# Pairwise bilinear field interactions of gathered embeddings feeding a three-layer MLP

A Trainium2 kernel in raw Bass, and a series of changes to it. Each change is traced through the code, then its result is given.

The batch of 2048 is processed in six tiles of 128 to 512 columns. For each tile Pool gathers embedding rows of 32 fields, two fields (a couple) at a time, into eight `rows` slots, using ids that SP loaded into `ids_sb`. The tensor engine transposes couples into three rotating `y_banks`, and the scalar engine copies them into 20 slots of `xt` plus four extra slots. In each of 124 steps the tensor engine multiplies by pair kernels, the vector engine multiplies the result with `xt` into `prod`, and strip matmuls sum the products into `accs`; field sums and dense inputs join them in a three-layer MLP. The scalar, vector and tensor engines walk one `PLAN`, and counting semaphores such as `gathered`, `y_full`, `act_read`, `y_read` and `fields_summed` order them.

## The inputs

The reference program's inputs, by name, type and shape:

~~~text
dense_ctx: float32 [2048, 16]
ids: int32 [2048, 32]
tbl_0: float32 [1000, 64]
tbl_1: float32 [125000, 64]
tbl_2: float32 [1250, 64]
tbl_3: float32 [12500, 64]
tbl_4: float32 [12500, 64]
tbl_5: float32 [1250, 64]
tbl_6: float32 [1000, 64]
tbl_7: float32 [1000, 64]
tbl_8: float32 [12500, 64]
tbl_9: float32 [12500, 64]
tbl_10: float32 [125000, 64]
tbl_11: float32 [12500, 64]
tbl_12: float32 [125000, 64]
tbl_13: float32 [12500, 64]
tbl_14: float32 [1250, 64]
tbl_15: float32 [1000, 64]
tbl_16: float32 [1250, 64]
tbl_17: float32 [1250, 64]
tbl_18: float32 [12500, 64]
tbl_19: float32 [1000, 64]
tbl_20: float32 [12500, 64]
tbl_21: float32 [1000, 64]
tbl_22: float32 [1000, 64]
tbl_23: float32 [1000, 64]
tbl_24: float32 [1000, 64]
tbl_25: float32 [1000, 64]
tbl_26: float32 [1250, 64]
tbl_27: float32 [1250, 64]
tbl_28: float32 [1000, 64]
tbl_29: float32 [1000, 64]
tbl_30: float32 [1000, 64]
tbl_31: float32 [1000, 64]
W_top1: float32 [544, 512]
b_top1: float32 [512]
W_top2: float32 [512, 256]
b_top2: float32 [256]
W_top3: float32 [256, 1]
L0_rec_kernels: float32 [496, 64, 64]
~~~

## The kernel

This version passes the check below.

~~~python
import concourse.bass as bass
from concourse import mybir
from contextlib import ExitStack
P = 128
BATCH, FIELDS, DIM = 2048, 32, 64
DENSE = 16
N1, N2 = 512, 256
COUPLES = FIELDS // 2
TILE = 512
WIDTHS = [128, 128, 256, 512, 512, 512]
TILES = len(WIDTHS)
GATHER_SLOTS = 8
XT_SLOTS = 20
FIRST_EXTRA = XT_SLOTS
EXTRAS = 4
Y_SLOTS = 3
GROUP_SLOTS = [4] * TILES
PROD_SLOTS = 8
SETS = COUPLES // 4
QUADRANTS = 4
STRIPS = 16
J1, J2 = N1 // P, N2 // P
K_CHUNKS = [2, 4, 8, 8, 8, 8, 8, 8, 8, 8, 8, 8, 8, 8, 8, 8, 6]
def steps_of_tile():
    steps = []
    for k in range(COUPLES):
        if k == COUPLES - 1:
            steps += [("inner", SETS - 1, n) for n in range(3)]
        steps += [("pair", k, m) for m in range(k - k % 2)]
        if k % 4 == 0 and k:
            steps += [("inner", k // 4 - 1, n) for n in range(3)]
    return steps
def inner_units(s, n):
    a, b, c, d, e, f, g, h = range(8 * s, 8 * s + 8)
    return [((a, (c, d)), (h, (e, f))),
            ((c, (b, d)), (f, (e, g))),
            ((g, (e, h)), (b, (a, d)))][n]
def units_of(step):
    kind, k, m = step
    if kind == "pair":
        return (2 * k, (2 * m, 2 * m + 1)), (2 * k + 1, (2 * m, 2 * m + 1))
    return inner_units(k, m)
STEPS = steps_of_tile()
N_STEPS = len(STEPS)
UNITS = 2 * N_STEPS
CHUNKS = -(-N_STEPS // (2 * STRIPS))
CHUNK_STEPS = 2 * STRIPS
PAIRS = FIELDS * (FIELDS - 1) // 2
assert sum(WIDTHS) == BATCH and 4 * UNITS // 2 >= PAIRS and sum(K_CHUNKS) == N_STEPS
def step_at(*step):
    return STEPS.index(step)
def k_chunk(d):
    c = 0
    while d >= sum(K_CHUNKS[:c + 1]):
        c += 1
    return c
def pack(t):
    return TILE // WIDTHS[t]
def groups(t):
    size = GROUP_SLOTS[t] * pack(t)
    return list(range(0, N_STEPS, size)) + [N_STEPS]
def group_number(t, d):
    return sum(len(groups(before)) - 1 for before in range(t)) + d // (GROUP_SLOTS[t] * pack(t))
def ends_chunk(t, g):
    end = groups(t)[g + 1]
    return end == N_STEPS or end % CHUNK_STEPS == 0
assert all(P % pack(t) == 0 and N_STEPS % pack(t) == 0 and CHUNK_STEPS % (GROUP_SLOTS[t] * pack(t)) == 0
           for t in range(TILES))
def unit_place(u):
    r = u % (QUADRANTS * STRIPS)
    return r % QUADRANTS, r // QUADRANTS
def last_step_of_couple(k):
    out = 0
    for d, (kind, a, b) in enumerate(STEPS):
        if kind == "pair" and k in (a, b) or kind == "inner" and a == k // 4:
            out = d
    return out
def first_step_of_couple(k):
    return min(d for d, (kind, a, _) in enumerate(STEPS) if kind == "pair" and a >= k)
def rowsets(t):
    return WIDTHS[t] // P
def first_block(t):
    return sum(WIDTHS[:t]) // P
PAUSED_TILES = 1
MLP_STEPS = (0, 8, 16, 24)
def per_visit(t):
    return 2 if pack(t) == 1 else 4
def ahead(t):
    return 6 if pack(t) == 1 else 8
def visits(t):
    if pack(t) == 1:
        return [(6, 8), (8, 20), (10, 36), (12, 56), (14, 72)]
    return [(8, 16), (12, 48)]
def visits_ahead(t):
    if pack(t) == 1:
        return [(0, 84), (2, 100), (4, 116)] if t > 1 else [(0, 112), (2, 116), (4, 120)]
    return [(0, 104), (4, 116)]
def first_tile_work():
    work = {d: [] for d in range(N_STEPS)}
    p = pack(0)
    for k in range(COUPLES):
        d = first_step_of_couple(k)
        d = d if k <= 8 else d - 3 if k < COUPLES - 1 else step_at("inner", SETS - 1, 0) - 9
        work[d // p * p].append(("couple", 0, k))
    for s, d in enumerate((first_step_of_couple(4), step_at("inner", 1, 0) - 6, step_at("inner", 2, 0) - 8,
                           step_at("inner", SETS - 1, 0) - 7)):
        work[d // p * p].append(("extra", 0, s))
    for k, d in visits_ahead(1):
        work[d // p * p].append(("couples", 1, k))
    work[100].append(("fields", 0, 0))
    return work
def later_tile_work(t):
    work = {d: [] for d in range(N_STEPS)}
    p = pack(t)
    for k, d in visits(t):
        work[d // p * p].append(("couples", t, k))
    work[visits(t)[-1][1] // p * p + 4].append(("fields", t, 0))
    if t + 1 < TILES:
        for k, d in visits_ahead(t + 1):
            work[d // p * p].append(("couples", t + 1, k))
    for d, what in zip(MLP_STEPS, (("mlp1", t - 1, 0), ("mlp1", t - 1, 1), ("mlp2", t - 1, 0), ("mlp3", t - 1, 0))):
        work[groups(t)[1] + d].append(what)
    work[0].append(("extra", t, 0))
    for s in range(1, SETS):
        work[(step_at("inner", s - 1, 2) + 10) // p * p].append(("extra", t, s))
    return work
def plan(t):
    work = first_tile_work() if t == 0 else later_tile_work(t)
    order = []
    for d in range(N_STEPS):
        order += work[d]
        order.append(("step", t, d))
        if d + 1 in groups(t):
            g = groups(t).index(d + 1) - 1
            if g > 0:
                order.append(("sum", t, g - 1))
            elif t > 0:
                order.append(("sum", t - 1, len(groups(t - 1)) - 2))
    if t == TILES - 1:
        order.append(("sum", t, len(groups(t)) - 2))
        order += [("mlp1", t, 0), ("mlp1", t, 1), ("mlp2", t, 0), ("mlp3", t, 0)]
    return order
PLAN = [what for t in range(TILES) for what in plan(t)]
Y_ORDER = [what for what in PLAN if what[0] not in ("sum", "extra") and (what[0] != "step" or what[2] % pack(what[1]) == 0)]
Y_USES = {what: u for u, what in enumerate(Y_ORDER)}
def runs_of(t):
    runs, d = [], 0
    while d < N_STEPS:
        (kind, k, m), n = STEPS[d], 1
        if d % pack(t) < pack(t) - 1 and kind == "pair" and STEPS[d + 1] == ("pair", k, m + 1):
            n = 1 + (slot_of(t, m + 1) == slot_of(t, m) + 1)
        runs.append((d, n))
        d += n
    return runs
def y_use(kind, t, n):
    return Y_USES[(kind, t, n // pack(t) * pack(t) if kind == "step" else n)]
def copy_use(t, k):
    for what in [("couple", t, k)] + [("couples", t, k - n) for n in range(per_visit(t))]:
        if what in Y_USES:
            return Y_USES[what]
def act_uses_through(u):
    return sum(what[0] != "step" for what in Y_ORDER[:u + 1])
def copied(t, k):
    return act_uses_through(copy_use(t, k))
GATHER_LEAD = 56
STEPS_BEFORE = {}
_steps = 0
for _what in PLAN:
    STEPS_BEFORE[_what] = _steps
    _steps += _what[0] == "step"
FULL_STEPS = [0]
for _t in range(TILES):
    for _d in range(N_STEPS):
        FULL_STEPS.append(FULL_STEPS[-1] + WIDTHS[_t] / TILE)
def steps_before_gather(t, k, i):
    what = Y_ORDER[copy_use(t, k)]
    goal = FULL_STEPS[STEPS_BEFORE[what]] - GATHER_LEAD + i + 2 * rowsets(t) * (k - what[2])
    return sum(done <= goal for done in FULL_STEPS) - 1 if goal > 0 else 0
def slot_of(t, k):
    return (COUPLES * t + k) % XT_SLOTS
def slots_of(t, step):
    kind, k, m = step
    if kind == "pair":
        return slot_of(t, m), slot_of(t, m)
    return [(slot_of(t, 4 * k + 1), slot_of(t, 4 * k + 2)),
            (FIRST_EXTRA, FIRST_EXTRA + 2), (FIRST_EXTRA + 1, FIRST_EXTRA + 3)][m]
def tower_program(nc, dense, ids, tables, pair_k, w1, w1z, b1, w2, b2, w3, out):
    f32, i32 = mybir.dt.float32, mybir.dt.int32
    ACT = mybir.ActivationFunctionType
    ALU = mybir.AluOpType
    with ExitStack() as ctx:
        def sb(name, shape, dt=f32):
            return ctx.enter_context(nc.sbuf_tensor(name, shape, dt))
        def bank(name, shape):
            return ctx.enter_context(nc.psum_tensor(name, shape, f32))
        def sem(name):
            return ctx.enter_context(nc.semaphore(name))
        kw = sb("kw", [P, N_STEPS, P])
        xt = sb("xt", [P, XT_SLOTS + EXTRAS, TILE])
        prod = sb("prod", [P, PROD_SLOTS, 2 * TILE])
        rows = sb("rows", [P, GATHER_SLOTS, TILE // P, 2, DIM])
        h_in = sb("h_in", [P, CHUNKS, TILE])
        z_rows = sb("z_rows", [P, TILE // P, 2, DIM])
        z_in = sb("z_in", [P, TILE])
        h1 = sb("h1", [P, J1, TILE])
        h2 = sb("h2", [P, J2, TILE])
        w1_sb = sb("w1_sb", [P, CHUNKS, N1])
        w1z_sb = sb("w1z_sb", [P, N1])
        w2_sb = sb("w2_sb", [P, J1, N2])
        w3_sb = sb("w3_sb", [P, J2])
        b1_sb = sb("b1_sb", [P, J1])
        b2_sb = sb("b2_sb", [P, J2])
        ids_sb = sb("ids_sb", [P, BATCH // P, FIELDS], i32)
        ident = sb("ident", [P, P])
        spare = sb("spare", [P, 2 * P])
        ones_strip = sb("ones_strip", [P, 62])
        y_banks = [bank(f"y{i}", [P, 2, TILE]) for i in range(Y_SLOTS)]
        accs = [bank(f"acc{i}", [P, TILE]) for i in range(2)]
        first_ids_loaded = sem("first_ids_loaded")
        ids_loaded = sem("ids_loaded")
        ident_zeroed = sem("ident_zeroed")
        strip_zeroed = sem("strip_zeroed")
        consts_made = sem("consts_made")
        z_rows_zeroed = sem("z_rows_zeroed")
        k_loaded = [sem(f"k_loaded{c}") for c in range(len(K_CHUNKS))]
        gathered = [sem(f"gathered{s}") for s in range(GATHER_SLOTS)]
        extra_made = sem("extra_made")
        y_full = sem("y_full")
        y_read = sem("y_read")
        act_read = sem("act_read")
        half_read = sem("half_read")
        summed = sem("summed")
        acc_read = sem("acc_read")
        paused = sem("paused")
        fields_summed = sem("fields_summed")
        fields_doubled = sem("fields_doubled")
        dense_loaded = sem("dense_loaded")
        small_loaded = sem("small_loaded")
        weights_loaded = sem("weights_loaded")
        out_stored = sem("out_stored")
        block = ctx.enter_context(nc.Block())
        def y_part(t, d, n=1):
            u, w, i = y_use("step", t, d), WIDTHS[t], d % pack(t)
            y = y_banks[u % Y_SLOTS][:, :, i * w:(i + n) * w]
            return y if n == 1 else y.rearrange("p h (s b) -> p s h b", s=n)
        def prod_part(t, d, n=1):
            w, i = WIDTHS[t], d % (GROUP_SLOTS[t] * pack(t))
            slot = PROD_SLOTS // 2 * (group_number(t, d) % 2) + i // pack(t)
            first = i % pack(t) * 2 * w
            part = prod[:, slot, first:first + 2 * n * w]
            return part.rearrange("p (h b) -> p h b", h=2) if n == 1 else part.rearrange("p (s h b) -> p s h b", s=n, h=2)
        def couples_part(u, t, count):
            w = WIDTHS[t]
            return y_banks[u % Y_SLOTS].rearrange("p h (c b) -> p (h c) b", b=w)[:, 0:count, :] if pack(t) > 1 else (
                y_banks[u % Y_SLOTS][:, 0:count, 0:w])
        def couple(t, k):
            return COUPLES * t + k
        def rows_in(n):
            return sum(16 * 2 * rowsets(m // COUPLES) for m in range(n % GATHER_SLOTS, n + 1, GATHER_SLOTS))
        @block.gpsimd
        def _(pool):
            pool.memset(ident[:], 0.0).then_inc(ident_zeroed, 1)
            pool.wait_ge(ident_zeroed, 1)
            pool.affine_select(out=ident[:], in_=ident[:], compare_op=ALU.not_equal, fill=1.0, base=0,
                               pattern=[[-1, P]], channel_multiplier=1).then_inc(consts_made, 1)
            pool.wait_ge(first_ids_loaded, 16)
            for t in range(TILES):
                if t == 1:
                    pool.wait_ge(ids_loaded, 16)
                for k in range(COUPLES):
                    n = couple(t, k)
                    s = n % GATHER_SLOTS
                    if n >= GATHER_SLOTS:
                        pool.wait_ge(y_full, copy_use(*divmod(n - GATHER_SLOTS, COUPLES)) + 1)
                        pool.wait_ge(fields_summed, n - GATHER_SLOTS + 1)
                    for h in range(2):
                        for c in range(rowsets(t)):
                            f = 2 * k + h
                            b = first_block(t) + c
                            steps = steps_before_gather(t, k, rowsets(t) * h + c) if t > 0 else 0
                            if steps > 0:
                                pool.wait_ge(y_read, steps)
                            elif t < PAUSED_TILES:
                                pauses = 2 * rowsets(t) * k + rowsets(t) * h + c
                                if pauses > 0:
                                    pool.wait_ge(paused, pauses)
                                pool.memset(spare[:], 0.0).then_inc(paused, 1)
                            pool.indirect_dma_start(
                                out=rows[:, s, c, h, :], out_offset=None, in_=tables[f],
                                in_offset=bass.IndirectOffsetOnAxis(ap=ids_sb[:, b, f:f + 1], axis=0)
                            ).then_inc(gathered[s], 16)
            for s in range(GATHER_SLOTS):
                pool.wait_ge(gathered[s], rows_in(COUPLES * TILES - GATHER_SLOTS + s))
        @block.sync
        def _(sp):
            sp.dma_start(ids_sb[:, 0:rowsets(0), :], ids[:, 0:rowsets(0), :]).then_inc(first_ids_loaded, 16)
            sp.dma_start(ids_sb[:, rowsets(0):, :], ids[:, rowsets(0):, :]).then_inc(ids_loaded, 16)
            first = 0
            for c, n in enumerate(K_CHUNKS):
                sp.dma_start(kw[:, first:first + n, :],
                             pair_k[:, first * P:(first + n) * P].rearrange("p (k e) -> p k e", e=P)
                             ).then_inc(k_loaded[c], 16)
                first += n
            sp.dma_start(b1_sb[:], b1).then_inc(small_loaded, 16)
            sp.dma_start(b2_sb[:], b2).then_inc(small_loaded, 16)
            sp.dma_start(w3_sb[:], w3).then_inc(small_loaded, 16)
            sp.dma_start(w1_sb[:], w1).then_inc(weights_loaded, 16)
            sp.dma_start(w1z_sb[:], w1z).then_inc(weights_loaded, 16)
            sp.dma_start(w2_sb[:], w2).then_inc(weights_loaded, 16)
            sp.wait_ge(z_rows_zeroed, 1)
            for t in range(TILES):
                if t > 0:
                    sp.wait_ge(y_full, y_use("fields", t - 1, 0) + 1)
                for half in range(2):
                    sp.dma_start(z_rows[:, 0:rowsets(t), half, FIELDS:FIELDS + DENSE],
                                 dense[:, first_block(t):first_block(t) + rowsets(t), :]).then_inc(dense_loaded, 16)
        @block.scalar
        def _(act):
            def copy_couples(t, k, count):
                u = copy_use(t, k)
                w = WIDTHS[t]
                act.wait_ge(y_full, u + 1)
                if couple(t, k) >= XT_SLOTS:
                    before, kb = divmod(couple(t, k) + count - 1 - XT_SLOTS, COUPLES)
                    act.wait_ge(y_read, N_STEPS * before + last_step_of_couple(kb) + 1)
                s = slot_of(t, k)
                nc.scalar.copy(xt[:, s:s + count, 0:w], couples_part(u, t, count)).then_inc(act_read, 1)
            def make_extra(t, s):
                b, d, e = [slot_of(t, 4 * s + n) for n in range(3)]
                g = slot_of(t, 4 * s + 3)
                act.wait_ge(act_read, copied(t, 4 * s + 3))
                if s > 0:
                    act.wait_ge(y_read, N_STEPS * t + step_at("inner", s - 1, 2) + 1)
                elif t > 0:
                    act.wait_ge(y_read, N_STEPS * (t - 1) + step_at("inner", SETS - 1, 2) + 1)
                x0, x1, x2, x3 = range(FIRST_EXTRA, FIRST_EXTRA + EXTRAS)
                w = WIDTHS[t]
                nc.scalar.copy(xt[0:DIM, x0, 0:w], xt[DIM:P, b, 0:w]).then_inc(extra_made, 1)
                nc.scalar.copy(xt[0:DIM, x3, 0:w], xt[0:DIM, b, 0:w]).then_inc(extra_made, 1)
                nc.scalar.copy(xt[DIM:P, x0:x3 + 1:3, 0:w], xt[DIM:P, d:d + 1, 0:w].to_broadcast([DIM, 2, w])
                               ).then_inc(extra_made, 1)
                nc.scalar.copy(xt[0:DIM, x1:x2 + 1, 0:w], xt[0:DIM, e:e + 1, 0:w].to_broadcast([DIM, 2, w])
                               ).then_inc(extra_made, 1)
                nc.scalar.copy(xt[DIM:P, x2, 0:w], xt[0:DIM, g, 0:w]).then_inc(extra_made, 1)
                nc.scalar.copy(xt[DIM:P, x1, 0:w], xt[DIM:P, g, 0:w]).then_inc(extra_made, 1)
            def read_acc(t, c):
                act.wait_ge(summed, group_number(t, min(CHUNK_STEPS * (c + 1), N_STEPS) - 1) + 1)
                if t > 0:
                    act.wait_ge(y_full, y_use("mlp1", t - 1, 1) + 1)
                w = WIDTHS[t]
                nc.scalar.copy(h_in[:, c, 0:w], accs[(CHUNKS * t + c) % 2][:, 0:w]).then_inc(acc_read, 1)
            def read_fields(t):
                u = y_use("fields", t, 0)
                w = WIDTHS[t]
                act.wait_ge(y_full, u + 1)
                nc.scalar.copy(z_in[:, 0:w], y_banks[u % Y_SLOTS][:, 0, 0:w]).then_inc(act_read, 1)
            def read_mlp1(t, pair):
                u = y_use("mlp1", t, pair)
                w = WIDTHS[t]
                if t == 0 and pair == 0:
                    act.wait_ge(small_loaded, 48)
                elif pair == 0:
                    act.wait_ge(y_full, y_use("mlp2", t - 1, 0) + 1)
                    act.wait_ge(out_stored, 16 * t)
                act.wait_ge(y_full, u + 1)
                for h, done in enumerate((half_read, act_read)):
                    j = 2 * pair + h
                    nc.scalar.activation(h1[:, j, 0:w], y_banks[u % Y_SLOTS][:, h, 0:w], ACT.Relu,
                                         bias=b1_sb[:, j:j + 1]).then_inc(done, 1)
            def read_mlp2(t):
                u = y_use("mlp2", t, 0)
                w = WIDTHS[t]
                if t > 0:
                    act.wait_ge(y_full, y_use("mlp3", t - 1, 0) + 1)
                act.wait_ge(y_full, u + 1)
                for j, done in enumerate((half_read, act_read)):
                    nc.scalar.activation(h2[:, j, 0:w], y_banks[u % Y_SLOTS][:, j, 0:w], ACT.Relu,
                                         bias=b2_sb[:, j:j + 1]).then_inc(done, 1)
            def read_mlp3(t):
                u = y_use("mlp3", t, 0)
                w = WIDTHS[t]
                act.wait_ge(y_full, u + 1)
                nc.scalar.copy(h1[0:1, 0, 0:w], y_banks[u % Y_SLOTS][0:1, 0, 0:w]).then_inc(act_read, 1)
                act.wait_ge(act_read, act_uses_through(u))
                act.dma_start(out[0:1, P * first_block(t):P * first_block(t) + w], h1[0:1, 0, 0:w]
                              ).then_inc(out_stored, 16)
            for what, t, n in PLAN:
                if what == "couple":
                    copy_couples(t, n, 1)
                elif what == "couples":
                    copy_couples(t, n, per_visit(t))
                elif what == "extra":
                    make_extra(t, n)
                elif what == "sum" and ends_chunk(t, n):
                    read_acc(t, groups(t)[n] // CHUNK_STEPS)
                elif what == "fields":
                    read_fields(t)
                elif what == "mlp1":
                    read_mlp1(t, n)
                elif what == "mlp2":
                    read_mlp2(t)
                elif what == "mlp3":
                    read_mlp3(t)
            act.wait_ge(out_stored, 16 * TILES)
        @block.vector
        def _(dve):
            dve.memset(ones_strip[:], 0.0).then_inc(strip_zeroed, 1)
            dve.memset(z_rows[:], 0.0).then_inc(z_rows_zeroed, 1)
            dve.wait_ge(strip_zeroed, 1)
            dve.memset(ones_strip[0:DIM, 30:31], 1.0).then_inc(consts_made, 1)
            dve.memset(ones_strip[DIM:P, 31:32], 1.0).then_inc(consts_made, 1)
            dve.wait_ge(z_rows_zeroed, 1)
            def field_sums(t, k):
                n = couple(t, k)
                dve.wait_ge(gathered[n % GATHER_SLOTS], rows_in(n))
                if k == 0 and t > 0:
                    dve.wait_ge(y_full, y_use("fields", t - 1, 0) + 1)
                nc.vector.reduce_sum(z_rows[:, 0:rowsets(t), 0, 2 * k:2 * k + 2],
                                     rows[:, n % GATHER_SLOTS, 0:rowsets(t), :, :], axis=mybir.AxisListType.X
                                     ).then_inc(fields_summed, 1)
                if k == COUPLES - 1:
                    dve.wait_ge(fields_summed, n + 1)
                    nc.vector.tensor_copy(z_rows[:, 0:rowsets(t), 1, 0:FIELDS], z_rows[:, 0:rowsets(t), 0, 0:FIELDS]
                                          ).then_inc(fields_doubled, 1)
            def multiply(t, d, n):
                g = group_number(t, d)
                w = WIDTHS[t]
                if d % pack(t) == 0:
                    dve.wait_ge(y_full, y_use("step", t, d) + 1)
                if g >= 2 and d in groups(t):
                    dve.wait_ge(summed, g - 1)
                if STEPS[d][0] == "inner" and STEPS[d][2] > 0:
                    dve.wait_ge(extra_made, 6 * (SETS * t + STEPS[d][1] + 1))
                m0, m1 = slots_of(t, STEPS[d])
                if n == 2:
                    x = xt[:, m0:m0 + 2, 0:w].rearrange("p s (h b) -> p s h b", h=1).to_broadcast([P, 2, 2, w])
                elif m0 == m1:
                    x = xt[:, m0:m0 + 1, 0:w].to_broadcast([P, 2, w])
                elif m0 < m1:
                    x = xt[:, m0:m1 + 1:m1 - m0, 0:w]
                nc.vector.tensor_tensor(prod_part(t, d, n), y_part(t, d, n), x, ALU.mult).then_inc(y_read, n)
            runs = [dict(runs_of(t)) for t in range(TILES)]
            for what, t, n in PLAN:
                if what == "couple":
                    field_sums(t, n)
                elif what == "couples":
                    for k in range(n, n + per_visit(t)):
                        field_sums(t, k)
                elif what == "step" and n in runs[t]:
                    multiply(t, n, runs[t][n])
        @block.tensor
        def _(pe):
            def take_y(u):
                if u >= Y_SLOTS:
                    kind, t, d = Y_ORDER[u - Y_SLOTS]
                    if kind == "step":
                        pe.wait_ge(y_read, N_STEPS * t + d + pack(t))
                    else:
                        pe.wait_ge(act_read, act_uses_through(u - Y_SLOTS))
                return y_banks[u % Y_SLOTS]
            def transpose_couples(t, k, count):
                u = copy_use(t, k)
                for h in range(count):
                    n = couple(t, k + h)
                    s = n % GATHER_SLOTS
                    pe.wait_ge(gathered[s], rows_in(n))
                    if h == 0:
                        take_y(u)
                        y = couples_part(u, t, count)
                    for c in range(rowsets(t)):
                        last = nc.tensor.transpose(y[:, h, P * c:P * c + P],
                                                   rows[:, s, c, :, :].rearrange("p h d -> p (h d)"), ident[:])
                last.then_inc(y_full, 1)
            def do_step(t, d):
                units = units_of(STEPS[d])
                pe.wait_ge(act_read, copied(t, max(units[0][0], units[1][0]) // 2))
                if t == 0 and (d == 0 or k_chunk(d) != k_chunk(d - 1)):
                    pe.wait_ge(k_loaded[k_chunk(d)], 16)
                if d % pack(t) == 0:
                    take_y(y_use("step", t, d))
                y = y_part(t, d)
                w = WIDTHS[t]
                for h in range(2):
                    part = slice(DIM * h, DIM * h + DIM)
                    last = nc.tensor.matmul(y[:, h, :], kw[part, d, :], xt[part, slot_of(t, units[h][0] // 2), 0:w],
                                            start=True, stop=True)
                if d % pack(t) == pack(t) - 1:
                    last.then_inc(y_full, 1)
            def sum_group(t, g):
                first, end = groups(t)[g:g + 2]
                c = CHUNKS * t + first // CHUNK_STEPS
                acc = accs[c % 2]
                w = WIDTHS[t]
                if first % CHUNK_STEPS == 0 and c >= 2:
                    pe.wait_ge(acc_read, c - 1)
                pe.wait_ge(y_read, N_STEPS * t + end)
                for u in range(2 * first, 2 * end):
                    q, s = unit_place(u)
                    last = nc.tensor.matmul(acc[32 * q:32 * q + 32, 0:w], ones_strip[:, 30 - 2 * s:62 - 2 * s],
                                            prod_part(t, u // 2)[:, u % 2, :],
                                            start=s == 0, stop=ends_chunk(t, g) and u >= 2 * end - QUADRANTS)
                last.then_inc(summed, 1)
            def transpose_fields(t):
                pe.wait_ge(fields_doubled, t + 1)
                pe.wait_ge(dense_loaded, 32 * (t + 1))
                y = take_y(y_use("fields", t, 0))
                for c in range(rowsets(t)):
                    last = nc.tensor.transpose(y[:, 0, P * c:P * c + P],
                                               z_rows[:, c, :, :].rearrange("p h d -> p (h d)"), ident[:])
                last.then_inc(y_full, 1)
            def mlp1(t, pair):
                if pair == 0:
                    if t == 0:
                        pe.wait_ge(weights_loaded, 48)
                    pe.wait_ge(act_read, act_uses_through(y_use("fields", t, 0)))
                    pe.wait_ge(acc_read, CHUNKS * (t + 1) - 1)
                w = WIDTHS[t]
                y = take_y(y_use("mlp1", t, pair))
                for h in range(2):
                    j = 2 * pair + h
                    for c in range(CHUNKS - 1):
                        nc.tensor.matmul(y[:, h, 0:w], w1_sb[:, c, j * P:(j + 1) * P], h_in[:, c, 0:w],
                                         start=c == 0, stop=False)
                for h in range(2):
                    part = slice(DIM * h, DIM * h + DIM)
                    j = 2 * pair + h
                    nc.tensor.matmul(y[:, h, 0:w], w1z_sb[part, j * P:(j + 1) * P], z_in[part, 0:w],
                                     start=False, stop=False)
                pe.wait_ge(acc_read, CHUNKS * (t + 1))
                for h in range(2):
                    j = 2 * pair + h
                    last = nc.tensor.matmul(y[:, h, 0:w], w1_sb[:, CHUNKS - 1, j * P:(j + 1) * P],
                                            h_in[:, CHUNKS - 1, 0:w], start=False, stop=True)
                last.then_inc(y_full, 1)
            def mlp2(t):
                u = y_use("mlp2", t, 0)
                w = WIDTHS[t]
                for c in range(J1):
                    if c % 2 == 0:
                        pe.wait_ge(half_read, 3 * t + c // 2 + 1)
                    else:
                        pe.wait_ge(act_read, act_uses_through(y_use("mlp1", t, c // 2)))
                    if c == 0:
                        y = take_y(u)
                    for j in range(J2):
                        last = nc.tensor.matmul(y[:, j, 0:w], w2_sb[:, c, j * P:(j + 1) * P], h1[:, c, 0:w],
                                                start=c == 0, stop=c == J1 - 1)
                last.then_inc(y_full, 1)
            def mlp3(t):
                pe.wait_ge(half_read, 3 * t + 3)
                y = take_y(y_use("mlp3", t, 0))
                w = WIDTHS[t]
                for c in range(J2):
                    if c == J2 - 1:
                        pe.wait_ge(act_read, act_uses_through(y_use("mlp2", t, 0)))
                    last = nc.tensor.matmul(y[0:1, 0, 0:w], w3_sb[:, c:c + 1], h2[:, c, 0:w],
                                            start=c == 0, stop=c == J2 - 1)
                last.then_inc(y_full, 1)
            pe.wait_ge(consts_made, 3)
            for what, t, n in PLAN:
                if what == "couple":
                    transpose_couples(t, n, 1)
                elif what == "couples":
                    transpose_couples(t, n, per_visit(t))
                elif what == "step":
                    do_step(t, n)
                elif what == "sum":
                    sum_group(t, n)
                elif what == "fields":
                    transpose_fields(t)
                elif what == "mlp1":
                    mlp1(t, n)
                elif what == "mlp2":
                    mlp2(t)
                elif what == "mlp3":
                    mlp3(t)
def kernel(**inputs):
    import numpy as np
    import concourse.bacc as bacc
    from concourse.bass_utils import run_bass_kernel_spmd
    f32 = mybir.dt.float32
    nc = bacc.Bacc("TRN2", target_bir_lowering=False, num_devices=1)
    arrays = {}
    def dram_in(name, a):
        a = np.ascontiguousarray(a)
        arrays[name] = a
        return nc.dram_tensor(name, a.shape, mybir.dt.from_np(a.dtype), kind="ExternalInput").ap()
    ids = np.asarray(inputs["ids"]).reshape(BATCH // P, P, FIELDS).transpose(1, 0, 2)
    dense = np.asarray(inputs["dense_ctx"]).reshape(BATCH // P, P, DENSE).transpose(1, 0, 2)
    index = {}
    for i in range(FIELDS):
        for j in range(i + 1, FIELDS):
            index[(i, j)] = len(index)
    pair_k = np.asarray(inputs["L0_rec_kernels"])
    w_top1 = np.asarray(inputs["W_top1"])
    k = np.zeros((P, N_STEPS, P), pair_k.dtype)
    w1 = np.zeros((CHUNKS, P, N1), w_top1.dtype)
    for d, step in enumerate(STEPS):
        for h, (i, targets) in enumerate(units_of(step)):
            u = 2 * d + h
            q, s = unit_place(u)
            for n, f in enumerate(targets):
                pair = index[(min(i, f), max(i, f))]
                k[DIM * h:DIM * h + DIM, d, DIM * n:DIM * n + DIM] = pair_k[pair] if i < f else pair_k[pair].T
                w1[u // (QUADRANTS * STRIPS), 32 * q + 2 * s + n] = w_top1[FIELDS + pair]
    w1z = np.zeros((P, N1), w_top1.dtype)
    for half in (0, DIM):
        w1z[half:half + FIELDS] = w_top1[:FIELDS]
        w1z[half + FIELDS:half + FIELDS + DENSE] = w_top1[FIELDS + PAIRS:]
    args = [
        dram_in("dense", dense),
        dram_in("ids", ids),
        [dram_in(f"tbl_{f}", np.asarray(inputs[f"tbl_{f}"])) for f in range(FIELDS)],
        dram_in("pair_k", k.reshape(P, N_STEPS * P)),
        dram_in("w1", w1.transpose(1, 0, 2)),
        dram_in("w1z", w1z),
        dram_in("b1", np.asarray(inputs["b_top1"]).reshape(J1, P).T),
        dram_in("w2", np.asarray(inputs["W_top2"]).reshape(J1, P, N2).transpose(1, 0, 2)),
        dram_in("b2", np.asarray(inputs["b_top2"]).reshape(J2, P).T),
        dram_in("w3", np.asarray(inputs["W_top3"]).reshape(J2, P).T),
        nc.dram_tensor("out", (1, BATCH), f32, kind="ExternalOutput").ap(),
    ]
    tower_program(nc, *args)
    r = run_bass_kernel_spmd(nc, [arrays], core_ids=[0])
    return r.results[0]["out"].reshape(BATCH, 1)
~~~

## The check

Each version is built for the chip and then run in the instruction-level simulator with its race detector on. The run must end, and the outputs must be finite and agree with the reference within bounds. A version can fail by a data race (a PSUM bank conflict among them), a semaphore race, a deadlock, NaN or inf, wrong values, a read of memory that it has not written, or a refusal by the build. The simulator fills memory that was never written with NaN and refuses most reads of bytes that still belong to an earlier tile.

## Change 1, to the kernel above

~~~diff
--- before.py
+++ after.py
@@ -388,7 +388,7 @@
                 if what == "couple":
                     copy_couples(t, n, 1)
                 elif what == "couples":
-                    copy_couples(t, n, per_visit(t))
+                    copy_couples(t, n, 2)
                 elif what == "extra":
                     make_extra(t, n)
                 elif what == "sum" and ends_chunk(t, n):
@@ -444,8 +444,8 @@
                 if what == "couple":
                     field_sums(t, n)
                 elif what == "couples":
-                    for k in range(n, n + per_visit(t)):
-                        field_sums(t, k)
+                    field_sums(t, n)
+                    field_sums(t, n + 1)
                 elif what == "step" and n in runs[t]:
                     multiply(t, n, runs[t][n])
         @block.tensor
~~~

Each "couples" entry now makes the scalar engine copy two couples and the vector engine sum two, instead of `per_visit(t)`, while the tensor engine still transposes `per_visit(t)`. Two things are to be checked: whether every couple that `transpose_couples` puts in a bank of `y_banks` is still copied into `xt` in every tile, and whether `fields_summed` and `fields_doubled` still reach every count that is waited for.

`per_visit(t)` is 4 in tiles 1 and 2, where `pack(t)` is 4 and 2; their entries are `("couples", t, k)` with k = 0, 4, 8, 12. `transpose_couples` fills four parts of the bank, while `copy_couples(t, n, 2)` moves couples k and k + 1. In tile 1 couples 0 and 1 go to `xt` slots 16 and 17; `slot_of` gives couples 2 and 3 slots 18 and 19. Tile 0 wrote slots 0 to 15 and the extras are 20 to 23, so 18 and 19 have no writer yet.

`act_read` still rises once per entry, so the waits on `copied(1, 3)` and `copied(1, 2)` pass. `make_extra(1, 0)` copies from slots 18 and 19, and `do_step(1, 0)`, on fields 4 and 5, streams slot 18. Both read unwritten `xt`.

The sums of tile 1 end at couple 13, so `fields_doubled` stays at 1 while `transpose_fields(1)` waits for 2, and `fields_summed` stops at 24 while tile 2's first gather needs 25. Both waits lie later: the transpose stands before step 52.

Verdict: it reads memory that it has not written, or goes out of bounds.

Result: the version read memory that it had not written, or went out of bounds.

~~~text
RuntimeError: Attempt to read data for sbuf tensor xt (id: 7) accessed memory that's uninitialized
~~~

## Change 2, to the kernel above

~~~diff
--- before.py
+++ after.py
@@ -216,7 +216,6 @@
         ones_strip = sb("ones_strip", [P, 62])
         y_banks = [bank(f"y{i}", [P, 2, TILE]) for i in range(Y_SLOTS)]
         accs = [bank(f"acc{i}", [P, TILE]) for i in range(2)]
-        first_ids_loaded = sem("first_ids_loaded")
         ids_loaded = sem("ids_loaded")
         ident_zeroed = sem("ident_zeroed")
         strip_zeroed = sem("strip_zeroed")
@@ -263,10 +262,10 @@
             pool.wait_ge(ident_zeroed, 1)
             pool.affine_select(out=ident[:], in_=ident[:], compare_op=ALU.not_equal, fill=1.0, base=0,
                                pattern=[[-1, P]], channel_multiplier=1).then_inc(consts_made, 1)
-            pool.wait_ge(first_ids_loaded, 16)
+            pool.wait_ge(ids_loaded, 16)
             for t in range(TILES):
                 if t == 1:
-                    pool.wait_ge(ids_loaded, 16)
+                    pool.wait_ge(ids_loaded, 32)
                 for k in range(COUPLES):
                     n = couple(t, k)
                     s = n % GATHER_SLOTS
@@ -293,7 +292,7 @@
                 pool.wait_ge(gathered[s], rows_in(COUPLES * TILES - GATHER_SLOTS + s))
         @block.sync
         def _(sp):
-            sp.dma_start(ids_sb[:, 0:rowsets(0), :], ids[:, 0:rowsets(0), :]).then_inc(first_ids_loaded, 16)
+            sp.dma_start(ids_sb[:, 0:rowsets(0), :], ids[:, 0:rowsets(0), :]).then_inc(ids_loaded, 16)
             sp.dma_start(ids_sb[:, rowsets(0):, :], ids[:, rowsets(0):, :]).then_inc(ids_loaded, 16)
             first = 0
             for c, n in enumerate(K_CHUNKS):
~~~

Both id loads now increment `ids_loaded`, Pool waits for 16 before the first tile and 32 before the second, and `first_ids_loaded` is removed. Two things are to be checked: whether a count of 16 on `ids_loaded` implies that the first load has landed in `ids_sb` before the first gathers read it, and whether 32 is reached and covers the ids of all later tiles.

The first load writes block 0 of `ids_sb`, since `rowsets(0)` is 1, and the second writes blocks 1 to 15. `sp` issues them back to back, each adding 16 to `ids_loaded`. Each spans 128 partitions, so each is split over 16 DMA engines, and every engine posts its own +1 once its share has landed.

Eight engines that have finished their shares of both loads have already added 16, while the other eight may still owe their partitions of the first load. The Trainium skill, "DMA: Bandwidth & Descriptors", states this hazard for two DMAs in flight on one semaphore. `pool.wait_ge(ids_loaded, 16)` can thus be met by a mix of increments of both loads, and the tile 0 gathers would take row indices from partitions of block 0 not yet written. A chip is exposed to this too.

The total is 2 * 16 = 32, so `pool.wait_ge(ids_loaded, 32)` is reached and covers all 16 blocks. The wait for 16, which runs first, is a semaphore race.

Verdict: it fails with a semaphore race.

Result: the version failed with a semaphore race.

~~~text
SemaphoreRace: Pool (I-58) waits for semaphore $100 ids_loaded >= 16, which can be met by SP (I-2292) (incremented it to 16) and also by SP (I-2293) (incremented it to 32): on hardware the wait may pass after either.
~~~

## Change 3, to the kernel above

~~~diff
--- before.py
+++ after.py
@@ -263,10 +263,8 @@
             pool.wait_ge(ident_zeroed, 1)
             pool.affine_select(out=ident[:], in_=ident[:], compare_op=ALU.not_equal, fill=1.0, base=0,
                                pattern=[[-1, P]], channel_multiplier=1).then_inc(consts_made, 1)
-            pool.wait_ge(first_ids_loaded, 16)
+            pool.wait_ge(ids_loaded, 16)
             for t in range(TILES):
-                if t == 1:
-                    pool.wait_ge(ids_loaded, 16)
                 for k in range(COUPLES):
                     n = couple(t, k)
                     s = n % GATHER_SLOTS
@@ -293,8 +291,7 @@
                 pool.wait_ge(gathered[s], rows_in(COUPLES * TILES - GATHER_SLOTS + s))
         @block.sync
         def _(sp):
-            sp.dma_start(ids_sb[:, 0:rowsets(0), :], ids[:, 0:rowsets(0), :]).then_inc(first_ids_loaded, 16)
-            sp.dma_start(ids_sb[:, rowsets(0):, :], ids[:, rowsets(0):, :]).then_inc(ids_loaded, 16)
+            sp.dma_start(ids_sb[:], ids).then_inc(ids_loaded, 16)
             first = 0
             for c, n in enumerate(K_CHUNKS):
                 sp.dma_start(kw[:, first:first + n, :],
~~~

One DMA now loads all of `ids_sb` and increments `ids_loaded`, and Pool waits for 16 once before the tile loop, with the second tile's wait removed. Two things are to be checked: whether the single wait at 16 covers the ids read by the gathers of every tile, and whether no remaining wait needs an increment of `first_ids_loaded`.

`ids` is arranged as 128 partitions by 16 blocks by 32 fields, the shape of `ids_sb`, so `sp.dma_start(ids_sb[:], ids)` writes every block. It is the only instruction that increments `ids_loaded`, by 16. With one source, a count of 16 is the full completion count, and the Trainium skill, "DMA: Bandwidth & Descriptors", states that the full 16 means all data has landed. The gathers read block `first_block(t) + c`: the tiles start at 0, 1, 2, 4, 8 and 12 and take 1, 1, 2, 4, 4 and 4 blocks, which is exactly 0 to 15. Pool's wait precedes the tile loop and no later line writes `ids_sb`, so the second tile needs no wait of its own.

`first_ids_loaded` keeps its declaration only. Its `then_inc` went with the split load, and `pool.wait_ge(first_ids_loaded, 16)` became a wait on `ids_loaded`. No other engine names either semaphore, so no wait lacks an increment. The loads of `kw` behind it on SP keep their own `k_loaded` semaphores, and every gather reads landed ids.

Verdict: it passes the check.

Result: the version passed the check.
